# A change to a kernel

A Trainium2 kernel in Tile for eight cores. Each change is traced through the code before it is run; then its result is given, and at the end why.

## The inputs

From the reference program:

~~~python
kernel_name = 'mk_xattn_ffn_d2_seqx_r4_c03969'
~~~

The reference program's inputs, by name, type and shape, before any split over the cores:

~~~text
x: bfloat16 [64, 128, 256]
ctx_1024: bfloat16 [64, 128, 256]
L0_xattn_igate_w: bfloat16 [4, 768]
L0_xattn_igate_b: bfloat16 [4]
L0_xattn_fgate_w: bfloat16 [4, 768]
L0_xattn_fgate_b: bfloat16 [4]
L0_xattn_out_w: bfloat16 [256]
L0_ffn_weight: bfloat16 [256, 256]
L1_xattn_Wq: bfloat16 [256, 256]
L1_xattn_Wkv: bfloat16 [256, 512]
L1_ffn_w_gate: bfloat16 [1024, 256]
L1_ffn_w_up: bfloat16 [1024, 256]
L1_ffn_w_down: bfloat16 [256, 1024]
~~~

## The kernel

This version passes the check below. Lines that stand in the diff are not repeated here, as marked.

~~~python
import numpy as np
from concourse import mybir
from concourse.libnrt import get_dma_mask_from_physical, logical_to_physical_core_id
A = mybir.AluOpType
F = mybir.ActivationFunctionType
X = mybir.AxisListType
ET = mybir.EngineType
BF = mybir.dt.bfloat16
F32 = mybir.dt.float32
F16 = mybir.dt.float16
NB = 8
S = 128
E = 256
NH = 4
DH = 64
INNER = 1024
LN_EPS = 1e-5
NEG = -1.0e30
R16 = 1536.0
R8 = 192.0
def input_shard_spec():
    shard = (("core_a", "core_b", "hbm"), None, None)
    return {"x": shard, "ctx_1024": shard}
def _phys(arm, rank):
    base = arm.logical - arm.logical % 8
    return logical_to_physical_core_id(base + rank, arm.node_id_4, trn_type="TRN2")
def _mask(arm, src, dst):
    return get_dma_mask_from_physical(_phys(arm, src), _phys(arm, dst))
def kernel(tc, ins, outs):
    nc = tc.nc
    V, AC, PL, PE, SP = nc.vector, nc.scalar, nc.gpsimd, nc.tensor, nc.sync
    with tc.sbuf_pool(name="sb", bufs=1) as sb, tc.psum_pool(name="ps", bufs=1) as pp:
        def T(name, shape, dt=BF):
            return sb.tile(shape, dt, name=name)
        def R(tag, shape, dt=BF, bufs=2):
            return sb.tile(shape, dt, name=tag, tag=tag, bufs=bufs)
# ... lines 37 to 62 stand in the diff
        SP.dma_start(out=wq[:], in_=ins["L1_xattn_Wq"].rearrange("(k p) i -> p k i", p=128))
        wkv = T("wkv", [128, 2, 2 * E])
        SP.dma_start(out=wkv[:], in_=ins["L1_xattn_Wkv"].rearrange("(k p) i -> p k i", p=128))
        wo = T("wo", [128, E])
        SP.dma_start(out=wo[:], in_=ins["L0_xattn_out_w"][:].rearrange("(o e) -> o e", o=1).broadcast_to([128, E]))
        wg = T("wg", [128, 8, E])
        SP.dma_start(out=wg[:], in_=ins["L1_ffn_w_gate"].rearrange("(k p) i -> p k i", p=128))
        wu = T("wu", [128, 8, E])
# ... lines 71 to 85 stand in the diff
                         fill=NEG, base=0, channel_multiplier=-1)
        ind = T("ind", [64, 32])
        V.tensor_copy(ind[0:32], idb[0:32, 0:32])
# ... lines 89 to 170 stand in the diff
        V.tensor_copy(asp[0:32], al[:])
        V.tensor_tensor(asp[32:64], al[:], asp[0:32], A.subtract)
        msp = T("msp", [64, 128])
        V.tensor_copy(msp[0:32], mx[:])
# ... lines 175 to 239 stand in the diff
                for j in range(2):
# ... lines 241 to 258 stand in the diff
            for r in range(2):
                for i, b in enumerate(bs):
                    o2 = dd[:, r, i * 256:(i + 1) * 256]
                    PE.matmul(o2.rearrange("p (j s) -> p j s", j=2), lhsT=idb[:], rhs=cm[:].unsqueeze(1).broadcast_to([128, 2, 128]),
                              start=(i == 0), stop=False, skip_group_check=True)
                    for j in range(2):
                        row = 4 * b + 2 * j + r
                        o1 = dd[:, r, i * 256 + j * 128:i * 256 + (j + 1) * 128]
                        PE.matmul(o1, lhsT=asp[:], rhs=ind[:, row:row + 1].broadcast_to([64, 128]), start=False, stop=False, skip_group_check=True)
                        PE.matmul(o1, lhsT=indm[:, row:row + 1].broadcast_to([64, 128]), rhs=msp[:], start=False, stop=(i == 1 and j == 1), skip_group_check=True)
                        PE.matmul(qk[:, r, i * 256 + j * 128:i * 256 + (j + 1) * 128],
                                  lhsT=cT[64 * r:64 * r + 64, j, b], rhs=qT[64 * r:64 * r + 64, j, b],
                                  start=True, stop=True)
            de = R("r_de", [128, 2, 512])
            AC.activation(de[:], dd[:], F.Exp)
            cc_ = R("r_cc", [128, 2, 512])
            V.tensor_tensor(cc_[:], qk[:], de[:], A.mult)
            hp = mm2("hp")
            hv = hp[:, :, 0:NH * (DH + 1)].rearrange("p b (h d) -> p b h d", h=NH)
            for i, b in enumerate(bs):
                for h in range(NH):
                    j, r = h // 2, h % 2
                    PE.matmul(hv[:, i, h], lhsT=cc_[:, r, i * 256 + j * 128:i * 256 + (j + 1) * 128],
# ... lines 282 to 381 stand in the diff
                                  start=(k == 0), stop=(k == 1))
            sg = R("r_sg", [128, INNER])
            AC.activation(sg[:], gg[:].rearrange("p a b -> p (a b)"), F.Silu, scale=sgx[:, b:b + 1])
            p = R("r_p", [128, INNER])
            m1 = T(f"m1{b}", [128, 1], F32)
            V.tensor_tensor_reduce(p[:], sg[:], uu[:].rearrange("p a b -> p (a b)"), sux[:, b:b + 1], 1e-5,
                                   A.mult, A.max, accum_out=m1[:])
            jn = R("r_jn", [128, INNER])
            m2 = T(f"m2{b}", [128, 1], F32)
            V.tensor_scalar(jn[:], p[:], -1.0, m1[:], A.mult, A.max, accum_out=m2[:])
            qs = T(f"qp{b}", [128, 1], F32)
# ... lines 393 to 409 stand in the diff
        gat = T("gat", [128, 8, NB, E])
        ov = outs[0].rearrange("(c b) s e -> s c b e", c=8)
        with tc.collective(replica_groups=[list(range(8))], shared_outs=[gat[:]], sems=NB) as cc:
            for arm in tc.SwitchCoreId([ET.Pool, ET.SP], n=256):
                r = arm.logical % 8
                if r == 0:
                    cc.wait_entry_barrier(synchronizes=[gat[:]])
                    n = sum(bin(_mask(arm, i, 0)).count("1") for i in range(1, 8))
                    for b in range(NB):
                        cc.wait_inc(cc.sems[b], n, acquire=[gat[:, :, b]])
                        SP.dma_start(out=ov[:, 0, b], in_=ys[b][:])
                        SP.dma_start(out=ov[:, 1:8, b], in_=gat[:, 1:8, b])
                else:
                    for b in range(NB):
                        cc.remote_dma(gat[:, r, b], ys[b][:], remote_sem=cc.sems[b],
                                      pid=_phys(arm, 0) % 8, routing_id=arm.pa.rid,
                                      dma_engine_mask=_mask(arm, r, 0))
~~~

## The check

Each version is built for the chip and then run in the instruction-level simulator with its race detector on. The run must end, and the outputs must be finite and agree with the reference within bounds. A version can fail by a data race, a semaphore race, a deadlock, NaN or inf, wrong values, a read of memory that it has not written, or a refusal by the build. The simulator fills memory that was never written with NaN and refuses most reads of bytes that still belong to an earlier tile. Tile gives a tile its slot at its first write; tiles of one tag take their slots in the order in which the code first writes them, while other ready work may be reordered; a deadlock over slots is found when the kernel is built. The race detector takes semaphore waits and drains, with what follows from them, as order. Queue order serves between TensorE's matmuls and transposes, except in the row-tile case below; on another engine it does not order a compute instruction's write after an earlier compute instruction's read, whatever the distance. It also counts as data races, when nothing orders them, two engines on one PSUM bank and 32-partition quadrant, reads included; two matmuls from different row tiles of one tiling mode into one bank and quadrant; and two Pool instructions in which different Q7 cores both read or both write the same 16 partitions, the cores being counted from each operand's start partition. A wait on an engine's compute instruction covers its earlier compute instructions. Most reads of SBUF or PSUM bytes last written under another tensor's name are refused, padding included.

## Change 1, to the kernel above

~~~diff
--- before.py
+++ after.py
@@ -37,26 +37,24 @@
         def mm2(name="mm2", dt=F32):
             return pp.tile([128, 2, 512], dt, name=name, tag="mm2", bufs=3)
         def tp(name="tp", dt=BF):
-            return pp.tile([128, 8, 128], dt, name=name, tag="tp", bufs=1)
+            return pp.tile([128, 4, 128], dt, name=name, tag="b1", bufs=2)
         def sm(shape, name="sm", dt=F32):
-            return pp.tile(shape, dt, name=name, tag="sm", bufs=1)
+            return pp.tile(shape, dt, name=name, tag="b1", bufs=2)
         x = T("x", [128, NB, E])
         c = T("c", [128, NB, E])
         xr = ins["x"].rearrange("b s e -> s b e")
         cr = ins["ctx_1024"].rearrange("b s e -> s b e")
+        AC.dma_start(out=c[:, 0:4], in_=cr[:, 0:4])
+        SP.dma_start(out=x[:, 0:4], in_=xr[:, 0:4])
+        AC.dma_start(out=c[:, 4:8], in_=cr[:, 4:8])
+        SP.dma_start(out=x[:, 4:8], in_=xr[:, 4:8])
+        AC.preload_act_table_set("natural_log_exp_and_others")
         gw = T("gw", [8, 3 * E])
-        SP.dma_start(out=x[:, 0:4], in_=xr[:, 0:4])
-        AC.dma_start(out=c[:, 0:4], in_=cr[:, 0:4])
-        SP.dma_start(out=x[:, 4:8], in_=xr[:, 4:8])
-        AC.dma_start(out=c[:, 4:8], in_=cr[:, 4:8])
         SP.dma_start(out=gw[0:4], in_=ins["L0_xattn_igate_w"][:, :])
         SP.dma_start(out=gw[4:8], in_=ins["L0_xattn_fgate_w"][:, :])
-        gb = T("gb", [32, 2])
+        gb = T("gb", [1, 2, NH])
         for j, nm in enumerate(("L0_xattn_igate_b", "L0_xattn_fgate_b")):
-            for b in range(NB):
-                (SP if j else AC).dma_start(
-                    out=gb[4 * b:4 * b + 4, j:j + 1],
-                    in_=ins[nm][:].rearrange("(h o) -> h o", o=1))
+            SP.dma_start(out=gb[:, j], in_=ins[nm][:].rearrange("(o h) -> o h", o=1))
         wf = T("wf", [128, 2, E])
         SP.dma_start(out=wf[:], in_=ins["L0_ffn_weight"].rearrange("(k p) i -> p k i", p=128))
         wq = T("wq", [128, 2, E])
@@ -71,15 +69,14 @@
         SP.dma_start(out=wu[:], in_=ins["L1_ffn_w_up"].rearrange("(k p) i -> p k i", p=128))
         wd = T("wd", [128, 2, INNER])
         SP.dma_start(out=wd[:], in_=ins["L1_ffn_w_down"].rearrange("(k p) i -> p k i", p=128))
-        AC.preload_act_table_set("natural_log_exp_and_others")
         idb = T("idb", [128, 128])
-        V.memset(idb[:], 0.0)
+        PL.memset(idb[:], 0.0)
         PL.affine_select(idb[:], idb[:], pattern=[[-1, 128]], compare_op=A.not_equal,
                          fill=1.0, base=0, channel_multiplier=1)
+        id32 = T("id32", [128, 128], F32)
+        V.tensor_copy(id32[:], idb[:])
         idh = T("idh", [128, 128], F16)
         V.tensor_copy(idh[:], idb[:])
-        id32 = T("id32", [32, 32], F32)
-        V.tensor_copy(id32[:], idb[0:32, 0:32])
         cm = T("cm", [128, 128])
         V.memset(cm[:], 0.0)
         PL.affine_select(cm[:], cm[:], pattern=[[1, 128]], compare_op=A.is_ge,
@@ -89,82 +86,86 @@
         V.tensor_copy(ind[32:64], idb[32:64, 32:64])
         indm = T("indm", [64, 32])
         V.tensor_scalar(indm[:], ind[:], -1.0, None, A.mult)
+        cen = T("cen", [128, 128])
+        V.memset(cen[:], 0.0)
+        V.memset(cen[0:64, 0:64], -1.0 / DH)
+        V.memset(cen[64:128, 64:128], -1.0 / DH)
+        V.tensor_tensor(cen[:], cen[:], idb[:], A.add)
         ones32 = T("ones32", [128, 128], F32)
-        V.memset(ones32[:], 1.0)
-        mhalf = T("mhalf", [128, 32], F32)
-        V.memset(mhalf[:], -0.5)
-        gbf = T("gbf", [32, 2], F32)
-        V.tensor_copy(gbf[:], gb[:])
-        w1 = T("w1", [128, E])
-        V.tensor_scalar(w1[:], wo[:], 1.0, None, A.add)
-        def ln_stats(src, name, bs):
-            n = len(bs)
-            st = T(name + "_st", [128, n, 6], F32)
-            mv = T(name + "_mv", [128, n, 2], F32)
-            for i, b in enumerate(bs):
-                V.bn_stats(st[:, i], src[:, b])
-                V.bn_aggr(mv[:, i], st[:, i])
-            ve = T(name + "_ve", [128, n], F32)
-            rs = T(name + "_rs", [128, n], F32)
-            PL.tensor_scalar(ve[:], mv[:, :, 1], LN_EPS, None, A.add)
-            PL.tensor_tensor(rs[:], ve[:], mhalf[:, 0:n], A.pow)
-            return mv, rs
-        def transposes(dst, src, ident, evac):
-            n = src.shape[1]
+        PL.memset(ones32[:], 1.0)
+        oneb = T("oneb", [128, 128])
+        PL.memset(oneb[:], 1.0)
+        va = T("va", [128, NB, NH, DH + 1])
+        PL.memset(va[:, :, :, DH:DH + 1], 1.0)
+        wfa = T("wfa", [128, 2, E + 1])
+        PL.memset(wfa[:, :, E:E + 1], 1.0)
+        kTa = T("kTa", [128, 2, NB, S + 1])
+        PL.memset(kTa[:, :, :, S:S + 1], 1.0)
+        vv = T("vv", [128, NB, E + 1])
+        PL.memset(vv[:, :, E:E + 1], 1.0)
+        def rsqrt(dst, src, scale, bias):
+            AC.activation(dst, src, F.Ln, scale=scale, bias=bias)
+            AC.activation(dst, dst, F.Exp, scale=-0.5)
+        def transpose_in(src, ident):
             t = tp(dt=src.dtype)
             for k in range(2):
-                for b in range(n):
-                    PE.transpose(t[:, k * n + b], src[:, b, k * 128:(k + 1) * 128], ident[:])
-            evac(dst, t[:, 0:2 * n].rearrange("p (k b) s -> p k b s", k=2))
-        def v_copy(dst, src):
-            V.tensor_copy(dst, src)
+                for b in range(2):
+                    PE.transpose(t[:, k * 2 + b], src[:, b, k * 128:(k + 1) * 128], ident[:])
+            return t[:].rearrange("p (k b) s -> p k b s", k=2)
         def a_copy(dst, src):
             AC.activation(dst, src, F.Copy)
         q = T("q", [128, NB, E])
         qT = T("qT", [128, 2, NB, S])
         cT = T("cT", [128, 2, NB, S])
+        for g in range(4):
+            sl = slice(2 * g, 2 * g + 2)
+            a_copy(cT[:, :, sl], transpose_in(c[:, sl], idb))
         for g in range(2):
-            sl = slice(4 * g, 4 * g + 4)
-            mv, rs = ln_stats(x[:, sl], f"ln0{g}", range(4))
+            st = T(f"st{g}", [128, 4, 6], F32)
+            mv = T(f"mv{g}", [128, 4, 2], F32)
+            for i in range(4):
+                V.bn_stats(st[:, i], x[:, 4 * g + i])
+                V.bn_aggr(mv[:, i], st[:, i])
+            rs = T(f"rs{g}", [128, 4], F32)
+            rsqrt(rs[:], mv[:, :, 1], 1.0, LN_EPS)
             for i in range(4):
                 V.tensor_scalar(q[:, 4 * g + i], x[:, 4 * g + i], mv[:, i, 0:1], rs[:, i:i + 1],
                                 A.subtract, A.mult)
-            transposes(cT[:, :, sl], c[:, sl], idb, a_copy)
-            transposes(qT[:, :, sl], q[:, sl], idb, v_copy)
+            for h in range(2):
+                sl = slice(4 * g + 2 * h, 4 * g + 2 * h + 2)
+                V.tensor_copy(qT[:, :, sl], transpose_in(q[:, sl], idb))
         gt = sm([128, 6, 8], "gt", BF)
         for k in range(6):
             PE.transpose(gt[:, k], gw[:, k * 128:(k + 1) * 128], idb[0:8, 0:8])
         gts = T("gts", [128, 6, 8], F32)
-        AC.activation(gts[:], gt[:], F.Copy)
-        gpad = T("gpad", [128, 4, NB, 2, NB, NH])
-        V.memset(gpad[:], 0.0)
-        for k in range(4):
-            for b in range(NB):
-                dst = gpad[:, k, b, :, b]
-                if k < 2:
-                    PL.tensor_copy(dst, gts[:, k].rearrange("p (j h) -> p j h", j=2))
-                else:
-                    PL.tensor_tensor(dst, gts[:, k].rearrange("p (j h) -> p j h", j=2),
-                                     gts[:, k + 2].rearrange("p (j h) -> p j h", j=2), A.add)
-        gp = sm([64, 128], "gp")
-        first = True
+        V.tensor_copy(gts[:], gt[:])
+        gwt = T("gwt", [128, 4, 8])
+        V.tensor_copy(gwt[:, 0:2], gts[:, 0:2])
+        V.tensor_tensor(gwt[:, 2:4], gts[:, 2:4], gts[:, 4:6], A.add)
+        gps = sm([128, 2, NB, NH], "gps")
+        for j in range(2):
+            PE.matmul(gps[:, j], lhsT=oneb[0:1], rhs=gb[:, j].unsqueeze(1).broadcast_to([1, NB, NH]),
+                      start=(j == 0), stop=False, skip_group_check=True)
         for b in range(NB):
             for k in range(4):
                 src = cT[:, k - 2, b] if k >= 2 else qT[:, k, b]
-                PE.matmul(gp[:], lhsT=gpad[:, k, b].rearrange("p j r h -> p (j r h)"), rhs=src,
-                          start=first, stop=(b == NB - 1 and k == 3))
-                first = False
+                PE.matmul(gps[:, :, b], lhsT=src, rhs=gwt[:, k].rearrange("p (j h) -> p j h", j=2),
+                          start=False, stop=(b == NB - 1 and k == 3), skip_group_check=True)
+        gsb = T("gsb", [128, 64], F32)
+        V.tensor_copy(gsb[:], gps[:].rearrange("p j b h -> p (j b h)"))
+        gp = sm([64, 128], "gp")
+        PE.transpose(gp[:], gsb[:], id32[:])
         fab = T("fab", [32, 128], F32)
-        AC.activation(fab[:], gp[32:64], F.Abs, bias=gbf[:, 1:2])
+        AC.activation(fab[:], gp[32:64], F.Abs)
         AC.activation(fab[:], fab[:], F.Exp, scale=-1.0)
         AC.activation(fab[:], fab[:], F.Ln, bias=1.0)
         fmn = T("fmn", [32, 128], F32)
-        V.tensor_scalar(fmn[:], gp[32:64], gbf[:, 1:2], 0.0, A.add, A.min)
+        V.tensor_scalar(fmn[:], gp[32:64], 0.0, None, A.min)
         cs = T("cs", [32, 129], F32)
         V.memset(cs[:, 0:1], 0.0)
         V.tensor_tensor_scan(cs[:, 1:129], fmn[:], fab[:], 0.0, A.add, A.subtract)
         al = T("al", [32, 128], F32)
-        V.scalar_tensor_tensor(al[:], gp[0:32], gbf[:, 0:1], cs[:, 0:128], A.add, A.subtract)
+        V.tensor_tensor(al[:], gp[0:32], cs[:, 0:128], A.subtract)
         mx = T("mx", [32, 128], F32)
         V.tensor_tensor_scan(mx[:], al[:], al[:], -3.0e38, A.max, A.max)
         asp = T("asp", [64, 128])
@@ -175,65 +176,64 @@
         V.tensor_tensor(msp[32:64], mx[:], msp[0:32], A.subtract)
         en = T("en", [32, 128], F32)
         V.tensor_tensor(en[:], cs[:, 1:129], mx[:], A.add)
-        V.tensor_scalar(en[:], en[:], -1.0, 40.0, A.mult, A.min)
+        V.tensor_scalar(en[:], en[:], -1.0, 25.0, A.mult, A.min)
         AC.activation(en[:], en[:], F.Exp)
         ent = sm([128, 32], "ent")
-        PE.transpose(ent[:], en[:], id32[:])
+        PE.transpose(ent[:], en[:], id32[0:32, 0:32])
         e8 = T("e8", [128, 32], F32)
         AC.activation(e8[:], ent[:], F.Copy, scale=8.0, bias=8.0e-8)
-        va = T("va", [128, NB, NH, DH + 1])
-        V.memset(va[:], 1.0)
-        vs = T("vs", [128, NB * NH], F32)
-        V.tensor_reduce(vs[:], c[:].rearrange("p b (h d) -> p (b h) d", h=NH), axis=X.X, op=A.add)
-        PL.tensor_scalar(vs[:], vs[:], 1.0 / DH, None, A.mult)
-        PL.tensor_tensor(va[:].rearrange("p b h d -> p (b h) d")[:, :, 0:DH],
-                         c[:].rearrange("p b (h d) -> p (b h) d", h=NH),
-                         vs[:].unsqueeze(2).broadcast_to([128, NB * NH, DH]), A.subtract)
+        for h in range(2):
+            vp = mm2("vc")
+            vv4 = vp[:].rearrange("p i (b j d) -> p (i b) j d", b=2, j=2)
+            for b in range(4):
+                for j in range(2):
+                    PE.matmul(vv4[:, b, j], lhsT=cT[:, j, 4 * h + b], rhs=cen[:], start=True, stop=True)
+            a_copy(va[:, 4 * h:4 * h + 4, :, 0:DH],
+                   vp[:].rearrange("p i (b h d) -> p (i b) h d", b=2, h=NH))
         asum = T("asum", [128, 4], F32)
-        jk = T("jk", [128, 2048])
-        for j, w in enumerate((wf, wg, wu, wd)):
-            n = w.shape[1] * w.shape[2]
-            AC.activation(jk[:, 0:n], w[:].rearrange("p a b -> p (a b)"), F.Abs, accum_out=asum[:, j:j + 1])
-        tot = sm([128, 4], "tot")
-        PE.matmul(tot[:], lhsT=ones32[:], rhs=asum[:], start=True, stop=True)
         wsc = T("wsc", [128, 4], F32)
-        V.tensor_scalar(wsc[:, 0:1], tot[:, 0:1], 1.0 / (E * E), 1e-5, A.mult, A.max)
-        V.tensor_scalar(wsc[:, 1:4], tot[:, 1:4], 1.0 / (E * INNER), 1e-5, A.mult, A.max)
-        wsn = T("wsn", [128, 4], F32)
-        V.tensor_scalar(wsn[:], wsc[:], -1.0, None, A.mult)
         wiv = T("wiv", [128, 4], F32)
-        V.reciprocal(wiv[:], wsc[:])
-        wt = {}
-        for j, (nm, w) in enumerate((("f", wf), ("g", wg), ("u", wu), ("d", wd))):
-            n = w.shape[1] * w.shape[2]
-            wfl = w[:].rearrange("p a b -> p (a b)")
-            q0 = w[:].rearrange("p a b -> p (a b)")
-            PL.tensor_scalar(q0, wfl, wsc[:, j:j + 1], wsn[:, j:j + 1], A.min, A.max)
-            PL.tensor_scalar(q0, q0, wiv[:, j:j + 1], R8, A.mult, A.add)
-            a, bcols = w.shape[1], w.shape[2]
-            qv = q0.rearrange("p (a b) -> p a b", a=a)
-            o = T("wt" + nm, [128, bcols // 128, a, 128])
-            blocks = [(i, k) for i in range(bcols // 128) for k in range(a)]
-            for s0 in range(0, len(blocks), 8):
-                part = blocks[s0:s0 + 8]
-                t = tp()
-                for m, (i, k) in enumerate(part):
-                    PE.transpose(t[:, m], qv[:, k, i * 128:(i + 1) * 128], idb[:])
-                of = o[:].rearrange("p i a o -> p (i a) o")
-                AC.activation(of[:, s0:s0 + len(part)], t[:, 0:len(part)], F.Copy, bias=-R8)
-            wt[nm] = o
+        def scale_of(j0, ws):
+            for j, w in enumerate(ws):
+                n = w.shape[1] * w.shape[2]
+                jk = R("r_jk", [128, 2048], bufs=1)
+                AC.activation(jk[:, 0:n], w[:].rearrange("p a b -> p (a b)"), F.Abs,
+                              accum_out=asum[:, j0 + j:j0 + j + 1])
+            m = len(ws)
+            tot = sm([128, 4], "tot")
+            PE.matmul(tot[:, 0:m], lhsT=ones32[:], rhs=asum[:, j0:j0 + m], start=True, stop=True)
+            sl = slice(j0, j0 + m)
+            V.tensor_scalar(wsc[:, sl], tot[:, 0:m], 1.0 / (128 * n), 1e-5, A.mult, A.max)
+            V.reciprocal(wiv[:, sl], wsc[:, sl])
+        def ternary(w, j):
+            f = w[:].rearrange("p a b -> p (a b)")
+            V.tensor_scalar(f, f, wiv[:, j:j + 1], R8, A.mult, A.add)
+            V.tensor_scalar(f, f, R8 + 1.0, R8 - 1.0, A.min, A.max)
+        scale_of(0, (wf,))
+        ternary(wf, 0)
+        wfm = T("wfm", [128, 2], F32)
+        V.tensor_reduce(wfm[:], wf[:], axis=X.X, op=A.add)
+        V.tensor_scalar(wfm[:], wfm[:], -1.0 / E, None, A.mult)
+        for k in range(2):
+            V.tensor_scalar(wf[:, k], wf[:, k], wfm[:, k:k + 1], None, A.add)
+        t = transpose_in(wf[:], idb)
+        V.tensor_copy(wfa[:, :, 0:E].rearrange("p k (a o) -> p k a o", a=2), t)
         wqT = T("wqT", [128, 2, 2, 128])
-        transposes(wqT[:], wq[:], idb, v_copy)
+        V.tensor_copy(wqT[:], transpose_in(wq[:], idb))
         wkT = T("wkT", [128, 2, 2, 128])
-        transposes(wkT[:], wkv[:, :, 0:E], idb, v_copy)
-        gps = mm2("gps")
+        V.tensor_copy(wkT[:], transpose_in(wkv[:, :, 0:E], idb))
+        gq = mm2("gq")
+        g32 = T("g32", [128, 2, E], F32)
+        gsum = T("gsum", [128, 2], F32)
         gT = T("gT", [128, 2, E])
         for j in range(2):
             for k in range(2):
-                PE.matmul(gps[:, 0, j * E:(j + 1) * E], lhsT=wkT[:, k, j], rhs=wqT[:, k].rearrange("p a b -> p (a b)"),
+                PE.matmul(gq[:, j, 0:E], lhsT=wkT[:, k, j], rhs=wqT[:, k].rearrange("p a b -> p (a b)"),
                           start=(k == 0), stop=(k == 1))
-        AC.activation(gT[:], gps[:, 0].rearrange("p (j i) -> p j i", j=2), F.Copy, scale=1.0 / 16.0)
-        kT = T("kT", [128, 2, NB, S])
+            AC.activation(g32[:, j], gq[:, j, 0:E], F.Copy, scale=1.0 / 16.0, accum_out=gsum[:, j:j + 1])
+        V.tensor_scalar(gsum[:], gsum[:], -1.0 / E, None, A.mult)
+        for j in range(2):
+            V.tensor_scalar(gT[:, j], g32[:, j], gsum[:, j:j + 1], None, A.add)
         for i in range(2):
             kp = mm2("kp")
             for hf in range(2):
@@ -241,18 +241,24 @@
                     PE.matmul(kp[:, hf], lhsT=gT[:, j, i * 128:(i + 1) * 128],
                               rhs=cT[:, j, 4 * hf:4 * hf + 4].rearrange("p b s -> p (b s)"),
                               start=(j == 0), stop=(j == 1))
-            AC.activation(kT[:, i], kp[:].rearrange("p a (b s) -> p (a b) s", b=4), F.Copy)
-        vv = T("vv", [128, NB, E + 1])
-        V.memset(vv[:, :, E:E + 1], 1.0)
-        for h in range(4):
+            a_copy(kTa[:, i, :, 0:S], kp[:].rearrange("p a (b s) -> p (a b) s", b=4))
+        for h in range(2):
             vp = mm2("vp")
-            for i in range(2):
+            vpv = vp[:].rearrange("p i (b e) -> p (i b) e", b=2)
+            for i in range(4):
                 for j in range(2):
-                    PE.matmul(vp[:, i, 0:E], lhsT=cT[:, j, 2 * h + i], rhs=wkv[:, j, E:2 * E],
+                    PE.matmul(vpv[:, i], lhsT=cT[:, j, 4 * h + i], rhs=wkv[:, j, E:2 * E],
                               start=(j == 0), stop=(j == 1))
-            AC.activation(vv[:, 2 * h:2 * h + 2, 0:E], vp[:, :, 0:E], F.Copy)
+            a_copy(vv[:, 4 * h:4 * h + 4, 0:E], vpv)
+        w1 = T("w1", [128, E])
+        PL.tensor_scalar(w1[:], wo[:], 1.0, None, A.add)
         x1 = T("x1", [128, NB, E])
-        for pr in range(4):
+        x2 = T("x2", [128, NB, E])
+        x3 = T("x3", [128, NB, E], F32)
+        xqT = T("xqT", [128, 2, NB, S])
+        sgx = T("sgx", [128, NB], F32)
+        sux = T("sux", [128, NB], F32)
+        def mlstm(pr):
             bs = (2 * pr, 2 * pr + 1)
             dd = mm2("dd")
             qk = mm2("qk")
@@ -282,100 +288,140 @@
                               rhs=va[:, b, h], start=True, stop=True)
             sq = R("r_sq", [128, 2, NH, DH])
             AC.activation(sq[:], hv[:, :, :, 0:DH], F.Square)
-            sa = T(f"sa{pr}", [128, 8], F32)
-            AC.activation(sa[:].rearrange("p (b h) -> p b h", b=2), hv[:, :, :, DH], F.Abs)
+            sa = T(f"sa{pr}", [128, 2, NH], F32)
+            AC.activation(sa[:], hv[:, :, :, DH], F.Abs)
             ss = T(f"ss{pr}", [128, 8], F32)
             V.tensor_reduce(ss[:], sq[:].rearrange("p b h d -> p (b h) d"), axis=X.X, op=A.add)
             nn = T(f"nn{pr}", [128, 8], F32)
-            V.scalar_tensor_tensor(nn[:], sa[:], 8.0e-8, e8[:, 8 * pr:8 * pr + 8], A.add, A.max)
-            V.scalar_tensor_tensor(nn[:], nn[:], LN_EPS, nn[:], A.mult, A.mult)
-            V.scalar_tensor_tensor(nn[:], ss[:], 1.0 / DH, nn[:], A.mult, A.add)
-            hs = T(f"hs{pr}", [128, 8], F32)
-            PL.tensor_tensor(hs[:], nn[:], mhalf[:, 0:8], A.pow)
+            V.scalar_tensor_tensor(nn[:], sa[:].rearrange("p b h -> p (b h)"), 8.0e-8, e8[:, 8 * pr:8 * pr + 8], A.add, A.max)
+            V.scalar_tensor_tensor(nn[:], nn[:], LN_EPS * DH, nn[:], A.mult, A.mult)
+            V.tensor_tensor(nn[:], ss[:], nn[:], A.add)
+            hs = T(f"hs{pr}", [128, 2, NH], F32)
+            rsqrt(hs[:].rearrange("p b h -> p (b h)"), nn[:], 1.0 / DH, 0.0)
             t1 = R("r_t1", [128, 2, E])
-            for i in range(2):
-                V.tensor_tensor(t1[:, i].rearrange("p (h d) -> p h d", h=NH), hv[:, i, :, 0:DH],
-                                hs[:, 4 * i:4 * i + 4].unsqueeze(2).broadcast_to([128, NH, DH]), A.mult)
-            V.tensor_tensor(t1[:], t1[:], w1[:].unsqueeze(1).broadcast_to([128, 2, E]), A.mult)
-            V.tensor_tensor(x1[:, 2 * pr:2 * pr + 2], t1[:], x[:, 2 * pr:2 * pr + 2], A.add)
-        x2 = T("x2", [128, NB, E], F32)
-        x3 = T("x3", [128, NB, E], F32)
-        xq = T("xq", [128, NB, E], F16)
-        xqT = T("xqT", [128, 2, NB, S])
-        sgx = T("sgx", [128, NB], F32)
-        sux = T("sux", [128, NB], F32)
-        for g in range(2):
-            sl = slice(4 * g, 4 * g + 4)
-            mv, rs = ln_stats(x1[:, sl], f"ln1{g}", range(4))
-            n1 = T(f"n1{g}", [128, 4, E])
-            for i in range(4):
-                V.tensor_scalar(n1[:, i], x1[:, 4 * g + i], mv[:, i, 0:1], rs[:, i:i + 1], A.subtract, A.mult)
-            n1T = T(f"n1T{g}", [128, 2, 4, S])
-            transposes(n1T[:], n1[:], idb, a_copy)
+            V.tensor_tensor(t1[:].rearrange("p b (h d) -> p b h d", h=NH), hv[:, :, :, 0:DH],
+                            hs[:].unsqueeze(3).broadcast_to([128, 2, NH, DH]), A.mult)
+            PL.tensor_tensor(t1[:], t1[:], w1[:].unsqueeze(1).broadcast_to([128, 2, E]), A.mult)
+            PL.tensor_tensor(x1[:, 2 * pr:2 * pr + 2], t1[:], x[:, 2 * pr:2 * pr + 2], A.add)
+        def stats(name, sums):
+            n = sums.shape[1]
+            m = T(name + "_m", [128, n], F32)
+            z = T(name + "_z", [128, n], F32)
+            V.tensor_scalar(m[:], sums[:, :, 0], 1.0 / E, None, A.mult)
+            V.tensor_tensor(m[:], m[:], m[:], A.mult)
+            V.scalar_tensor_tensor(z[:], sums[:, :, 1], 1.0 / E, m[:], A.mult, A.subtract)
+            V.tensor_scalar(z[:], z[:], 0.0, None, A.max)
+            r = T(name + "_r", [128, n], F32)
+            rsqrt(r[:], z[:], 1.0, LN_EPS)
+            return r
+        def transposed(src, name):
+            t = transpose_in(src, idb)
+            xT = R(name, [128, 2, 2, S])
+            a_copy(xT[:], t)
+            sT = R(name + "q", [128, 2, 2, S])
+            AC.activation(sT[:], t, F.Square)
+            return xT, sT
+        def linear0(pr):
+            sl = slice(2 * pr, 2 * pr + 2)
+            xT, sT = transposed(x1[:, sl], "r_x1T")
             fo = mm2("fo")
-            fv = fo[:].rearrange("p a (b e) -> p (a b) e", b=2)
-            for i in range(4):
+            for i in range(2):
                 for k in range(2):
-                    PE.matmul(fv[:, i], lhsT=n1T[:, k, i], rhs=wt["f"][:, k].rearrange("p a o -> p (a o)"),
+                    PE.matmul(fo[:, i, 0:E + 1], lhsT=xT[:, k, i], rhs=wfa[:, k], start=(k == 0), stop=(k == 1))
+                for k in range(2):
+                    PE.matmul(fo[:, i, E + 1:E + 2], lhsT=sT[:, k, i], rhs=oneb[:, 0:1], start=(k == 0), stop=(k == 1))
+            r = stats(f"l0{pr}", fo[:, :, E:E + 2])
+            V.tensor_scalar(r[:], r[:], wsc[:, 0:1], None, A.mult)
+            for i in range(2):
+                V.scalar_tensor_tensor(x2[:, 2 * pr + i], fo[:, i, 0:E], r[:, i:i + 1], x1[:, 2 * pr + i], A.mult, A.add)
+        def attn1(pr):
+            sl = slice(2 * pr, 2 * pr + 2)
+            xT, sT = transposed(x2[:, sl], "r_x2T")
+            sc = sm([128, 2, 256], "sc")
+            for i in range(2):
+                for k in range(2):
+                    PE.matmul(sc[:, i, 0:S + 1], lhsT=xT[:, k, i], rhs=kTa[:, k, 2 * pr + i],
                               start=(k == 0), stop=(k == 1))
-            V.scalar_tensor_tensor(x2[:, sl].rearrange("p b e -> p (b e)"), fo[:].rearrange("p a b -> p (a b)"),
-                                   wsc[:, 0:1], x1[:, sl].rearrange("p b e -> p (b e)"), A.mult, A.add)
-            mv, rs = ln_stats(x2[:, sl], f"ln2{g}", range(4))
-            n2 = T(f"n2{g}", [128, 4, E])
-            for i in range(4):
-                V.tensor_scalar(n2[:, i], x2[:, 4 * g + i], mv[:, i, 0:1], rs[:, i:i + 1], A.subtract, A.mult)
-            n2T = T(f"n2T{g}", [128, 2, 4, S])
-            transposes(n2T[:], n2[:], idb, a_copy)
-            sc = mm2("sc")
-            for i in range(4):
                 for k in range(2):
-                    PE.matmul(sc[:, 0, i * 128:(i + 1) * 128], lhsT=n2T[:, k, i], rhs=kT[:, k, 4 * g + i],
-                              start=(k == 0), stop=(k == 1))
-            nm = T(f"nm{g}", [128, 4], F32)
-            V.tensor_reduce(nm[:], sc[:, 0].rearrange("p (b s) -> p b s", b=4), axis=X.X, op=A.max, negate=True)
-            pe_ = T(f"pe{g}", [128, 4, S])
-            for i in range(4):
-                AC.activation(pe_[:, i], sc[:, 0, i * 128:(i + 1) * 128], F.Exp, bias=nm[:, i:i + 1])
+                    PE.matmul(sc[:, i, S + 1:S + 2], lhsT=sT[:, k, i], rhs=oneb[:, 0:1], start=(k == 0), stop=(k == 1))
+            nm = T(f"nm{pr}", [128, 2], F32)
+            V.tensor_reduce(nm[:], sc[:, :, 0:S], axis=X.X, op=A.max, negate=True)
+            r = stats(f"l1{pr}", sc[:, :, S:S + 2])
+            V.tensor_tensor(nm[:], nm[:], r[:], A.mult)
+            pe_ = R("r_pe", [128, 2, S])
+            for i in range(2):
+                AC.activation(pe_[:, i], sc[:, i, 0:S], F.Exp, scale=r[:, i:i + 1], bias=nm[:, i:i + 1])
             pt = tp()
-            for i in range(4):
+            for i in range(2):
                 PE.transpose(pt[:, i], pe_[:, i], idb[:])
-            pT = T(f"pT{g}", [128, 4, S])
-            V.tensor_copy(pT[:], pt[:, 0:4])
-            for h in range(2):
-                av = mm2("av")
-                for i in range(2):
-                    PE.matmul(av[:, i, 0:E + 1], lhsT=pT[:, 2 * h + i], rhs=vv[:, 4 * g + 2 * h + i],
-                              start=True, stop=True)
-                rc = T(f"rc{g}{h}", [128, 2], F32)
-                V.reciprocal(rc[:], av[:, :, E])
-                for i in range(2):
-                    b = 4 * g + 2 * h + i
-                    V.scalar_tensor_tensor(x3[:, b], av[:, i, 0:E], rc[:, i:i + 1], x2[:, b], A.mult, A.add)
-            mv, rs = ln_stats(x3[:, sl], f"ln3{g}", range(4))
-            n3 = T(f"n3{g}", [128, 4, E], F32)
-            am = T(f"am{g}", [128, 4], F32)
-            for i in range(4):
-                PL.tensor_scalar(n3[:, i], x3[:, 4 * g + i], mv[:, i, 0:1], rs[:, i:i + 1], A.subtract, A.mult)
-            V.tensor_reduce(am[:], n3[:], axis=X.X, op=A.max, apply_absolute_value=True)
+            pT = R("r_pT1", [128, 2, S])
+            V.tensor_copy(pT[:], pt[:, 0:2])
+            av = mm2("av")
+            for i in range(2):
+                PE.matmul(av[:, i, 0:E + 1], lhsT=pT[:, i], rhs=vv[:, 2 * pr + i], start=True, stop=True)
+            rc = T(f"rc{pr}", [128, 2], F32)
+            V.reciprocal(rc[:], av[:, :, E])
+            sm3 = T(f"sm3{pr}", [128, 2], F32)
+            for i in range(2):
+                b = 2 * pr + i
+                V.scalar_tensor_tensor(x3[:, b], av[:, i, 0:E], rc[:, i:i + 1], x2[:, b], A.mult, A.add,
+                                       accum_out=sm3[:, i:i + 1])
+            V.tensor_scalar(sm3[:], sm3[:], -1.0 / E, None, A.mult)
+            xc = R("r_xc", [128, 2, E], F32)
+            sq3 = T(f"sq3{pr}", [128, 2], F32)
+            for i in range(2):
+                PL.tensor_scalar(xc[:, i], x3[:, 2 * pr + i], sm3[:, i:i + 1], None, A.add)
+                jk = R("r_jk3", [128, E])
+                AC.activation(jk[:], x3[:, 2 * pr + i], F.Square, bias=sm3[:, i:i + 1], accum_out=sq3[:, i:i + 1])
+            r3 = T(f"r3{pr}", [128, 2], F32)
+            rsqrt(r3[:], sq3[:], 1.0 / E, LN_EPS)
+            am = T(f"am{pr}", [128, 2], F32)
+            V.tensor_reduce(am[:], xc[:], axis=X.X, op=A.max, apply_absolute_value=True)
+            V.tensor_tensor(am[:], am[:], r3[:], A.mult)
             V.tensor_scalar(am[:], am[:], 1e-5, 1.0 / 127.0, A.max, A.mult)
-            qs = T(f"qs{g}", [128, 4], F32)
+            qs = T(f"qs{pr}", [128, 2], F32)
             V.reciprocal(qs[:], am[:])
-            for i in range(4):
-                V.tensor_scalar(xq[:, 4 * g + i], n3[:, i], qs[:, i:i + 1], R16, A.mult, A.add)
+            V.tensor_tensor(qs[:], qs[:], r3[:], A.mult)
+            xq = R("r_xq", [128, 2, E], F16)
+            for i in range(2):
+                PL.tensor_scalar(xq[:, i], xc[:, i], qs[:, i:i + 1], R16, A.mult, A.add)
             PL.tensor_scalar(sgx[:, sl], am[:], wsc[:, 1:2], None, A.mult)
             PL.tensor_scalar(sux[:, sl], am[:], wsc[:, 2:3], None, A.mult)
-            def evq(dst, src):
-                AC.activation(dst, src, F.Copy, bias=-R16)
-            transposes(xqT[:, :, sl], xq[:, sl], idh, evq)
+            AC.activation(xqT[:, :, sl], transpose_in(xq[:], idh), F.Copy, bias=-R16)
+        wt = {}
+        def big_weights():
+            scale_of(1, (wg, wu, wd))
+            for j, (nm, w) in enumerate((("g", wg), ("u", wu), ("d", wd)), 1):
+                ternary(w, j)
+                a, bcols = w.shape[1], w.shape[2]
+                o = T("wt" + nm, [128, bcols // 128, a, 128])
+                of = o[:].rearrange("p i a o -> p (i a) o")
+                blocks = [(i, k) for i in range(bcols // 128) for k in range(a)]
+                for s0 in range(0, len(blocks), 4):
+                    t = tp()
+                    for m, (i, k) in enumerate(blocks[s0:s0 + 4]):
+                        PE.transpose(t[:, m], w[:, k, i * 128:(i + 1) * 128], idb[:])
+                    AC.activation(of[:, s0:s0 + 4], t[:], F.Copy, bias=-R8)
+                wt[nm] = o[:].rearrange("p i a o -> p i (a o)")
+        mlstm(0)
+        mlstm(1)
+        linear0(0)
+        mlstm(2)
+        linear0(1)
+        big_weights()
+        attn1(0)
+        mlstm(3)
+        linear0(2)
+        attn1(1)
+        linear0(3)
+        attn1(2)
+        attn1(3)
         AC.preload_act_table(F.Silu)
         ys = []
-        wgv = wt["g"][:].rearrange("p i a o -> p i (a o)")
-        wuv = wt["u"][:].rearrange("p i a o -> p i (a o)")
-        wdv = wt["d"][:].rearrange("p i a o -> p i (a o)")
         for b in range(NB):
             gg = mm2("gg")
             uu = mm2("uu")
-            for dst, w in ((gg, wgv), (uu, wuv)):
+            for dst, w in ((gg, wt["g"]), (uu, wt["u"])):
                 for n in range(2):
                     for k in range(2):
                         PE.matmul(dst[:, n], lhsT=xqT[:, k, b], rhs=w[:, k, n * 512:(n + 1) * 512],
@@ -393,17 +439,19 @@
             V.tensor_scalar(m2[:], m2[:], 1.0 / 127.0, None, A.mult)
             V.reciprocal(qs[:], m2[:])
             yc = T(f"yc{b}", [128, 1], F32)
-            PL.tensor_scalar(yc[:], m2[:], wsc[:, 3:4], None, A.mult)
+            V.tensor_scalar(yc[:], m2[:], wsc[:, 3:4], None, A.mult)
             pq = R("r_pq", [128, INNER], F16)
-            V.tensor_scalar(pq[:], p[:], qs[:], R16, A.mult, A.add)
-            t = tp(dt=F16)
-            for k in range(8):
-                PE.transpose(t[:, k], pq[:, k * 128:(k + 1) * 128], idh[:])
             pT = R("r_pT", [128, 8, 128])
-            AC.activation(pT[:], t[:], F.Copy, bias=-R16)
+            for h in range(2):
+                sl = slice(h * 512, h * 512 + 512)
+                V.tensor_scalar(pq[:, sl], p[:, sl], qs[:], R16, A.mult, A.add)
+                t = tp(dt=F16)
+                for k in range(4):
+                    PE.transpose(t[:, k], pq[:, (4 * h + k) * 128:(4 * h + k + 1) * 128], idh[:])
+                AC.activation(pT[:, 4 * h:4 * h + 4], t[:], F.Copy, bias=-R16)
             yp = sm([128, E], "yp")
             for k in range(8):
-                PE.matmul(yp[:], lhsT=pT[:, k], rhs=wdv[:, k], start=(k == 0), stop=(k == 7))
+                PE.matmul(yp[:], lhsT=pT[:, k], rhs=wt["d"][:, k], start=(k == 0), stop=(k == 7))
             y = T(f"y{b}", [128, E])
             V.scalar_tensor_tensor(y[:], yp[:], yc[:], x3[:, b], A.mult, A.add)
             ys.append(y)
~~~

### Trace

1. Hunks in order.
 - Hunk 1: tag "tp" (1 buffer) and tag "sm" (1 buffer) become one tag "b1" with 2 buffers. `tp` shrinks to [128,4,128]. Loads of `c` and `x` are reordered, and `gb` becomes [1,2,NH].
 - Hunk 2: `idb` is set by Pool, `id32` grows to [128,128], and the table preload moves up.
 - Hunk 3: adds `cen`, `oneb`, and ones columns in `va`, `wfa`, `kTa`, `vv`. `pow` is replaced by Ln and Exp. The gate product is turned round (`gps`, `gsb`, `gp`).
 - Hunk 4: the clamp goes from 40 to 25. `va` comes from TensorE, the weights are made ternary in another order, and `wf` and `gT` are centred.
 - Hunk 5: `kTa`, `vv`, and `mlstm` as a function.
 - Hunk 6: `linear0`, `attn1` and `big_weights`, called per pair of batches.
 - Hunk 7: the final loop uses half transposes.

2. PSUM space. `mm2` is 2*512*4 = 4096 bytes, two banks, times 3 buffers = 6 banks. The largest "b1" tile is `sc`, 2*256*4 = 2048 bytes, one bank, times 2. The total is 8 banks of 8, so it fits exactly.

3. Can the shared tag "b1" deadlock?
 - First trips: the `transpose_in` tiles alternate, each freed by one copy. Then come `gt`, `gps`, `gp`. `gp` takes the slot of `gt`, freed by `V.tensor_copy(gts[:], gt[:])`. `gp` needs `gsb`, which only reads `gps`. `ent` takes the slot of `gps`, which is freed by then.
 - Middle: in `attn1` the order is t, `sc`, `pt`, t. `sc` needs `xT` and `sT`, which need only t. `pt` takes the slot of t. The last t takes the slot of `sc`, whose final reader is the Exp into `pe_`, before `pt`.
 - Last: t, t, `yp`. `yp` needs both halves of `pT`, and each t is freed by its own Copy. No holder waits on a later tile of the tag.

4. Tag "mm2". In `mlstm`, `dd`, `qk` and `hp` use three slots, and `hp` needs `cc_`, made from the first two. `fo` and `av` are single. In the last loop `gg` and `uu` use two, and the third slot serves the next `gg`. Nothing later is needed to free them.

5. Gate accumulation: do the bits survive?
 - `start=(j == 0)` with `gps[:, 0]`, M = 128, clears the bank's bits in all four quadrants and writes columns 0 to 31.
 - j = 1 with `start=False` finds clear bits and overwrites columns 32 to 63, as the Trainium skill's PSUM page gives for a matmul without the first flag.
 - The 32 products then add to columns j*32 + b*4 + h, with `gps[:, :, b]` of [128,2,4] against `gwt[:, k]` of [128,2,4].
 - The bias matmul has K = 1 at row 0 and the rest K = 128, so they are not two row tiles of one tiling mode.
 - `gsb` is "p (j b h)", so the transposed `gp` rows are j*32 + 4b + h. That is the row `ind[:, row:row + 1]` uses with `row = 4 * b + 2 * j + r`. The identity is fp32, like `gsb`. The biases are now inside `gp`, which matches their removal from the Abs, min and subtract lines.

6. `va` by matmul. `cen` has blocks of -1/64 on 64x64 plus the identity, 63/64 on the diagonal, exact in bf16. `vv4[:, b, j]` is 128 columns. With (i b) of stride 256 it covers 4*256 = 1024 columns. The evacuation "p i (b h d)" gives d = 64, filling `va[..., 0:DH]`. Column DH comes from the Pool memset, so every element read has a writer.

7. Ternary weights. `f * wiv + R8` is rounded to bf16 at spacing 1 around 192, then clamped to 191..193. Clamping after rounding gives the same -1, 0, 1 as before. `n` after the loop in `scale_of` is 512 for `wf` and 2048 for the other three; 128*n is E*E and E*INNER.
 For `wf`, the sum is about 49152, held in fp32. `-sum/256` added to 192 + t yields t minus the row mean. That is the centring over inputs that makes `x1` times `wfa` equal the layer norm's numerator. The column of 1 gives the sum of x.

8. `linear0`: does the second group damage the first? `fo[:, i, E + 1:E + 2]` with start clears the bits of the bank holding `fo[:, i, 0:E + 1]`. That first group has already had k = 0 and k = 1, and only bits are cleared, so its data stand. `sc` places i = 0 and i = 1 in one bank, each group finished before the next start. Sound for the same reason.

9. `stats`: `sums[:, :, 0]` is the sum and `sums[:, :, 1]` the sum of squares. `z` is the mean square less the squared mean, floored at 0. Each Vector instruction has one PSUM tensor input; `m`, `x1`, `x2` and `hs` are in SBUF. No second PSUM operand appears in `nn` or `t1` either.

10. `attn1`. `gT` has c dims on partitions and x dims along the row, so subtracting the row mean centres over x dims. The score is then x2·k times r. `nm` is -max times r and the Exp takes `scale=r` and `bias=nm`; consistent, since r > 0. `accum_out` on the `x3` line gives the row sum. `sm3` becomes -mean and `sq3` the centred square sum. `qs = r3/am` and `xq = xc*qs + R16` rounds at spacing 1 in fp16. `sgx` uses the `am` that includes `r3`.

11. Rsqrt by tables. Can Ln see zero or too large a value? With the clamp 25, `e8` is at most about 8*7.2e10 = 5.8e11. Its square times 1e-5 is about 3.3e18, finite. The floor 8e-8 keeps `nn` positive, and elsewhere 1e-5 is added. Ln and Exp share the preloaded set, and the errors the Trainium skill measures for exp, near 165 ULP, are small here.

12. Is `bias=LN_EPS` with `F.Ln` legal? The passing code gives Ln a constant bias of 1.0 and Copy constants such as -R16. The Trainium skill's ScalarE page allows an immediate or a per-partition pointer for the bias. Whether the builder accepts any constant for a function other than Copy is not printed; this stays an open risk.

13. Pool. `w1`, `t1`, `x1`, `xc`, `xq` and `sgx` are SBUF operands only, all starting at partition 0, so each Q7 core keeps its own partitions. No PSUM reaches Pool, and Tile sets the waits.

14. Names and space. `st{g}`, `l0{pr}_m`, `sq3{pr}` and `qs{pr}` do not clash with `qp{b}`. `gpad` (4 KiB), the normalised copies and half of `x2` go; `cen`, `oneb` and the ring tiles come in at smaller cost. `wt` holds views used after `big_weights()`, and each `linear0` precedes its `attn1`. In the last loop each half of `pq` and `pT` is written before its reader, and `yc` moves to Vector.

15. Weighing. No race, slot cycle, unwritten read or wrong index came out. The riskiest new access is the second start in one bank of `fo` and `sc`, closed by clearing bits and not data. The remaining doubt is a builder refusal of the Ln bias constant, then rounding near the bounds. The forecast is a pass.

Verdict before the run: it passes the check (chance of passing: 70 in 100).

### Result

The version passed the check.

## Why change 1 passed

A near version read memory that it had not written, or went out of bounds:

~~~text
concourse.bass_interp.WorkerFailure: Worker process crashed during simulation: 1 (exit code 1), 2 (exit code 1), 3 (exit code 1), 4 (exit code 1), 5 (exit code 1), 6 (exit code 1), 7 (exit code 1), 8 (exit code 1)
Worker 1 raised RuntimeError: Attempt to read data for sbuf tensor wsc_347 (id: 52) accessed memory that's uninitialized
(The other workers' errors are in this exception's `raised`, and on stderr.)
~~~

From that version to this one:

~~~diff
--- before.py
+++ after.py
@@ -409,9 +409,9 @@
         mlstm(2)
         linear0(1)
+        big_weights()
         attn1(0)
         mlstm(3)
         linear0(2)
         attn1(1)
-        big_weights()
         linear0(3)
         attn1(2)
~~~

The call order of the new functions is where the near version broke. `attn1` reads columns 1 and 2 of `wsc` in `PL.tensor_scalar(sgx[:, sl], am[:], wsc[:, 1:2], None, A.mult)` and, with `wsc[:, 2:3]`, in the `sux` line. `scale_of(0, (wf,))` writes only column 0, all that `linear0` needs. Columns 1 to 3 come from `scale_of(1, (wg, wu, wd))`, which stands inside `big_weights()`.

The passing order calls `big_weights()` directly before `attn1(0)`, so Tile sees the write first and makes `attn1(0)` wait for it. The near version called it after `attn1(1)`. There `attn1(0)` is traced with no earlier writer of those columns, so nothing can make it wait. Its message names the tensor: `sbuf tensor wsc_347` "accessed memory that's uninitialized" in worker 1; all eight workers crashed with exit code 1, and the errors of the other seven are not printed. The message prints no column and no instruction; in the near version the only reads of columns 1 to 3 called before `big_weights()` are the `sgx` and `sux` lines of `attn1(0)` and `attn1(1)`. The only differing line is the placement of `big_weights()`.

The deciding rule comes from the check and the message: most reads of bytes not yet written are refused, as this one of `wsc` was. That Tile tracks dependences in code order fits both runs.

The trace in hindsight. The forecast was right, but its reasons did not close the risk that the near version exposes. Step 10 takes up `sgx` and speaks only of `am`. Step 14 checks order by "`wt` holds views used after `big_weights()`, and each `linear0` precedes its `attn1`", which is true yet leaves out `wsc[:, 1:3]`. Step 15's "unwritten read" was therefore a correct conclusion without that check behind it. No step that the forecast rests on is false. Step 1 is wrong in one detail: it has `big_weights` called per pair of batches, but it is called once, so its place among the `attn1` calls is what matters. The pass settles step 12's open doubt for the builder: `F.Ln` with `bias=LN_EPS` was accepted. It also settles the slot order of steps 3 and 4 for the build. The simulator pass does not show how either behaves on a chip; not run.

To carry over. When a kernel is regrouped into functions called in an interleaved order, list for each call every slice of a shared tensor that it reads, and find the earlier call that writes that slice; here two different calls of `scale_of` filled `wsc`, one column 0 and the other columns 1 to 3.
